# A change to a kernel

A Trainium2 kernel in raw Bass. Each change is traced through the code before it is run; then its result is given, and at the end why.

## The inputs

From the reference program:

~~~python
kernel_name = 'mk_recurrent_d2_jaxref_r8_0e2e03'
~~~

The reference program's inputs, by name, type and shape:

~~~text
L0_attn_x: float32 [32, 256, 128]
L0_attn_Wg_w: float32 [128, 128]
L0_attn_Wg_b: float32 [128]
L0_attn_Wr_w: float32 [128, 128]
L0_attn_Wr_b: float32 [128]
L0_attn_Wk_w: float32 [128, 128]
L0_attn_Wk_b: float32 [128]
L0_attn_Wv_w: float32 [128, 128]
L0_attn_Wv_b: float32 [128]
L0_attn_Wo_w: float32 [128, 128]
L0_attn_Wo_b: float32 [128]
L0_attn_mg: float32 [128]
L0_attn_mr: float32 [128]
L0_attn_mk: float32 [128]
L0_attn_mv: float32 [128]
L0_attn_w: float32 [16, 8]
L0_attn_u: float32 [16, 8]
L0_ffn_W1: float32 [8, 128, 512]
L0_ffn_b1: float32 [8, 512]
L0_ffn_W2: float32 [8, 512, 128]
L0_ffn_b2: float32 [8, 128]
L1_attn_Wqkv: float32 [384, 128]
L1_attn_Wproj: float32 [128, 128]
L1_attn_bproj: float32 [128]
L1_ffn_gate_w: float32 [8, 128]
L1_ffn_gate_b: float32 [8]
L1_ffn_w1: float32 [8, 128, 128]
L1_ffn_b1: float32 [8, 128]
L1_ffn_w2: float32 [8, 128, 128]
L1_ffn_b2: float32 [8, 128]
L1_ffn_w3: float32 [8, 128, 128]
L1_ffn_b3: float32 [8, 128]
~~~

## The kernel

This version passes the check below. Parts that the changes do not touch are left out, as marked.

~~~python
import concourse.bass as bass
from concourse import mybir
from contextlib import ExitStack
P = 128
TB = 4
NT = TB * P
SEQ = 256
NSEQ = NT // SEQ
H, HD = 16, 8
E = 8
FF = 512
FC = FF // P
EPS = 1e-5
C_MIX = 0
C_BR, C_BK, C_BV, C_U, C_W = 4, 5, 6, 7, 8
C_LB1 = 9
C_LB2 = C_LB1 + E
C_BG = C_LB2 + E
NCOL = C_BG + 1
PE_AV = (0, 2)
G_, R_, K_, V_ = 0, 1, 2, 3
MIXED = (R_, G_)
RW = P + 1
NU = 6
class Signal:
    def __init__(self, sem, per, start=0):
        self.sem, self.per, self.start = sem, per, start
    def at(self, i, n):
        return i * self.per + (n + self.start)
class Chain:
    def __init__(self, eng, sem):
        self.eng, self.sem, self.base, self.n, self.i, self.per, self.first = eng, sem, 0, 0, 0, 0, 0
    def enter(self, i, per, start=0):
        self.base += self.n
        self.first = start * per
        self.i, self.per, self.n = i, per, 0
    def leave(self, blocks):
        assert self.n == self.per, f"chain: {self.n} steps, not {self.per}"
        self.base += blocks * self.per
        self.i, self.per, self.n, self.first = 0, 0, 0, 0
    def add(self, ins):
        ins.then_inc(self.sem, 1)
        self.n += 1
        return ins
    def link(self, ins):
        self.add(ins)
        self.eng.wait_ge(self.sem, self.i * self.per + (self.base + self.n - self.first))
def two_layers(nc, x, w4, wo, w1b, w2, wqkv, wproj, gate, l1, l2, l3, cols, rows, b2, b3, consts, out):
    fp = mybir.dt.float32
    i32 = mybir.dt.int32
    ALU = mybir.AluOpType
    ACT = mybir.ActivationFunctionType
    X = mybir.AxisListType.X
    ntok = x.shape[0]
    NTILE = ntok // P
    NB = ntok // NT
    NTL = -(-(NTILE + E - 1) // NU) * NU
    NONE = 1 << 24
    WB = FF + FC
    xs = nc.dram_tensor("xs", [NTL * P, RW], fp).ap()
    gs = nc.dram_tensor("gs", [ntok, P], fp).ap()
    ctx = ExitStack()
    with ctx:
        def sb(name, shape, dt=fp):
            return ctx.enter_context(nc.sbuf_tensor(name, shape, dt))
        def bank(name):
            return ctx.enter_context(nc.psum_tensor(name, [P, 512], fp))
        def sem(name):
            return ctx.enter_context(nc.semaphore(name))
        def signal(name, per=1, start=0):
            return Signal(sem(name), per, start)
        x_all = sb("x_all", [P, NTILE, P])
# ... lines 73 to 95 left out
        gateb_bc = rows_sb[:, 2 * P:2 * P + E]
# ... lines 97 to 103 left out
        center = sb("center", [P, P])
# ... lines 105 to 109 left out
        WORK = 16384
        work = sb("work", [P, WORK])
        used = [0]
        def part(n):
            used[0] += n
            assert used[0] <= WORK
            return work[:, used[0] - n:used[0]]
        def lay(ap, pat, **kw):
            return ap.rearrange(pat, **kw)
        banks = [bank(f"bank{n}") for n in range(8)]
# ... lines 120 to 137 left out
        th = [part(NT) for _ in range(2)]
# ... lines 139 to 141 left out
        v1, kv, acc, wkv, rw, sq, o, oT = (part(NT) for _ in range(8))
# ... lines 143 to 155 left out
        prod = part(H * H * HD)
        av = [part(H * H * HD) for _ in range(2)]
        S = [part(H * H) for _ in range(2)]
        A = [part(H * H) for _ in range(2)]
        mx = [part(H) for _ in range(2)]
        den, rden = part(TB * H), part(TB * H)
        red = part(P)
        o1, oT1, th1, gy = (part(NT) for _ in range(4))
        y = [part(NT) for _ in range(2)]
        ysc = [part(NT) for _ in range(2)]
        h1s = [part(NT) for _ in range(2)]
        gw = [lay(part(TB * E), "p (j e) -> p j e", j=TB) for _ in range(5)]
        cw_ = [lay(part(TB * E), "p (j e) -> p j e", j=TB) for _ in range(2)]
        sm = [part(TB) for _ in range(4)]
        nmr_all, hbp = part(NTILE), part(P)
# ... lines 171 to 178 left out
        dve_own, act_own = sem("dve_own"), sem("act_own")
# ... lines 180 to 194 left out
        a_rw = signal("a_rw")
        a_th = signal("a_th")
        a_c = signal("a_c")
# ... lines 198 to 201 left out
        a_oTp = signal("a_oTp")
        a_oT = signal("a_oT")
# ... lines 204 to 222 left out
        b_lgs = signal("b_lgs")
        b_ex = signal("b_ex")
        b_cw = signal("b_cw")
# ... lines 226 to 234 left out
        b_av = signal("b_av", TB)
        b_avp = signal("b_avp", max(1, len(PE_AV)))
        b_avr = signal("b_avr", max(1, TB - len(PE_AV)))
        b_of = signal("b_of", TB)
        b_oTp = signal("b_oTp")
# ... lines 240 to 252 left out
        def hid(n, e, edge=False):
            if n == 1:
                return 1 if edge else 2 * e
            return 2 * e + 3 - edge
        def tiles(i):
            return bass.ds(i * TB, TB)
        def tile_of(i, j):
            return bass.ds(i * TB + j, 1)
        def col(n):
            return cols_sb[:, n:n + 1]
        def byt(ap):
            return ap.rearrange("p (j d) -> p j d", j=TB)
        def byseq(ap):
            return ap.rearrange("p (b t) -> p b t", b=NSEQ)
        def av_summed(t):
            pe = [u for u in range(TB) if u in PE_AV]
            no = [u for u in range(TB) if u not in PE_AV]
            return (b_avp, pe.index(t) + 1) if t in pe else (b_avr, no.index(t) + 1)
        block = ctx.enter_context(nc.Block())
        NX = 4
        CH = NTILE // NX
# ... lines 274 to 276 left out
        NI = NTL // NU
        W_ALL, WB_ALL, WE_ALL = 16 * 8, 16 * 7, 16 * 3
# ... lines 279 to 320 left out
        def _(pool):
# ... lines 322 to 324 left out
            nc.gpsimd.memset(fill, 0.0)
            nc.gpsimd.iota(tid[:, :], pattern=[[P, NTILE]], base=0, channel_multiplier=1).then_inc(tid_ready, 1)
            nc.gpsimd.drain()
            nc.gpsimd.memset(fill[:, :, P:RW].bitcast(i32), NONE).then_inc(fill_ready, 1)
            pool.wait_ge(fill_done, 16 * (NTL // 9))
            def scatter(n, p):
                pool.wait_ge(a_xn.sem, a_xn.at(n, 1))
                pool.sem_inc(pool_turn, 1)
                for j in range(TB):
                    nc.gpsimd.indirect_dma_start(xs, bass.IndirectOffsetOnAxis(idx[p][:, j:j + 1], 0), xnrow[p][:, j, :], None).then_inc(a_scat[p], 16)
            def add_bias(n):
                pool.wait_ge(a_se.sem, a_se.at(n, 1))
                nc.gpsimd.tensor_tensor(s_all[:, tiles(n), :], s_all[:, tiles(n), :], bo_bc.unsqueeze(1).to_broadcast([P, TB, P]), ALU.add).then_inc(a_bo.sem, 1)
            def differences(n, p, first=False):
                pool.wait_ge(a_xnT.sem, a_xnT.at(n, 1))
                if not first:
                    pool.wait_ge(a_mix.sem, a_mix.at(n, 0))
                nc.gpsimd.tensor_tensor(byseq(diff), xnT[p][:, :, 1:SEQ + 1], xnT[p][:, :, 0:SEQ], ALU.subtract).then_inc(a_d.sem, 1)
            scatter(0, 0)
            differences(0, 0, first=True)
            scatter(1, 1)
            differences(1, 1)
            scatter(2, 0)
            differences(2, 0)
            scatter(3, 1)
# ... lines 350 to 358 left out
            with pool.Fori(0, NI) as i:
                for u in range(NU):
                    pool.wait_ge(e_g.sem, e_g.at(i * NU + u, 1))
                    pool.sem_inc(pool_turn, 1)
                    nc.gpsimd.indirect_dma_start(gs, bass.IndirectOffsetOnAxis(xsb[u][:, P:RW].bitcast(i32), 0), gout[u], None,
                                                 bounds_check=ntok - 1, oob_is_err=False).then_inc(e_sc[u], 16)
            for c in range(NX):
                pool.wait_ge(sg_ready, c + 1)
                c_ = slice(c * CH, (c + 1) * CH)
                nc.gpsimd.tensor_tensor(x_all[:, c_, :], x_all[:, c_, :], s_all[:, c_, :], ALU.add).then_inc(x1_ready, 1)
            def weigh_v(i, t, first):
                pool.wait_ge(b_a.sem, b_a.at(i, t + 1))
                s_, n = av_summed((t + 2) % TB)
                if t >= 2:
                    pool.wait_ge(s_.sem, s_.at(i, n))
                elif not first:
                    pool.wait_ge(s_.sem, s_.at(i, n - s_.per))
                a_b = A[t % 2].rearrange("p (h g) -> p g h", h=H).unsqueeze(3).to_broadcast([P, H, H, HD])
                v_b = kvs[:, t, :, HD:2 * HD].unsqueeze(2).to_broadcast([P, H, H, HD])
                nc.gpsimd.tensor_tensor(av[t % 2].rearrange("p (g h d) -> p g h d", g=H, h=H), a_b, v_b, ALU.mult).then_inc(b_av.sem, 1)
            def add_expert(i, p, e):
                if e == 0:
                    pool.wait_ge(b_yi.sem, b_yi.at(i, 1))
                else:
                    pool.wait_ge(b_ya.sem, b_ya.at(i, e))
                pool.wait_ge(b_ys.sem, b_ys.at(i, e + 1))
                nc.gpsimd.tensor_tensor(y[p], y[p], ysc[e % 2], ALU.add).then_inc(b_ya.sem, 1)
            def add_x(i):
                pool.wait_ge(b_sp.sem, b_sp.at(i, 1))
                nc.gpsimd.tensor_tensor(byt(sp1), byt(sp1), hbp.unsqueeze(1).to_broadcast([P, TB, P]), ALU.add).then_inc(b_sb.sem, 1)
                pool.wait_ge(b_sb.sem, b_sb.at(i, 1))
                pool.wait_ge(b_gy.sem, b_gy.at(i, 1))
                nc.gpsimd.tensor_tensor(fin, sp1, gy, ALU.mult).then_inc(b_fin.sem, 1)
                pool.wait_ge(b_fin.sem, b_fin.at(i, 1))
                pool.wait_ge(out_done, i * 16 + 16)
                nc.gpsimd.tensor_tensor(obuf[:, :, :], byt(fin), x_all[:, tiles(i), :], ALU.add).then_inc(b_out.sem, 1)
            def layer1(i, p, first=False):
                if not first:
                    add_expert(i - 1, 1 - p, 7)
                weigh_v(i, 0, first)
                add_expert(i, p, 0)
                for t in range(1, TB):
                    add_expert(i, p, 2 * t - 1)
                    weigh_v(i, t, first)
                    add_expert(i, p, 2 * t)
                if not first:
                    add_x(i - 1)
# ... lines 406 to 413 left out
        def _(act):
# ... lines 415 to 423 left out
            av_(rstd_all[:, :], mv_all[:, :, 1], ACT.Sqrt, bias=eps1[:, 0:1]).then_inc(sd_ready, 1)
            def copy_xnT(n, p):
                act.wait_ge(a_xT.sem, a_xT.at(n, 1))
                tp = banks[0][:, :].rearrange("p (b t) -> p b t", b=NSEQ)
                av_(xnT[p][:, :, 1:SEQ + 1], tp, ACT.Copy)
                av_(xnT[p][:, :, 0:1], tp[:, :, SEQ - 1:SEQ], ACT.Copy).then_inc(a_xnT.sem, 1)
            def values0(n):
                act.wait_ge(a_proj.sem, a_proj.at(n, 1))
                av_(v1, banks[1][:, :], ACT.Identity, bias=col(C_BV)).then_inc(a_v.sem, 1)
            def gate0(n, p):
                act.wait_ge(a_proj.sem, a_proj.at(n, 4))
                av_(th[p], banks[4][:, :], ACT.Tanh, bias=hbg[:, :], scale=0.5).then_inc(a_th.sem, 1)
            def out0(n):
                act.wait_ge(a_s.sem, a_s.at(n, 1))
                av_(s_all[:, tiles(n), :], byt(banks[6][:, :]), ACT.Copy).then_inc(a_se.sem, 1)
            def block0(i, p, first=False, left=3):
                act.wait_ge(a_c.sem, a_c.at(i, 1))
                av_(sq, banks[5][:, :], ACT.Square).then_inc(a_sq.sem, 1)
                if left >= 2:
                    copy_xnT(i + 2, p)
                act.wait_ge(a_vs.sem, a_vs.at(i, 1))
                av_(sd, vs, ACT.Sqrt, bias=eps1[:, 1:2], scale=4.0 / HD).then_inc(a_sd.sem, 1)
                if left >= 1:
                    values0(i + 1)
                if not first:
                    out0(i - 1)
                if left >= 1:
                    gate0(i + 1, 1 - p)
# ... lines 452 to 463 left out
            def rows_T(k, b):
                act.wait_ge(e_T.sem, e_T.at(k, 1))
                av_(xsT[b], banks[0][:, b * P:(b + 1) * P], ACT.Copy).then_inc(e_xs.sem, 1)
            def tile0(k, u, first=False, last=False):
                b = u % 2
                act.wait_ge(e_h.sem, e_h.at(k, 1))
# ... lines 470 to 489 left out
            av_(rstd_all[:, :], mv_all[:, :, 1], ACT.Sqrt, bias=eps1[:, 0:1]).then_inc(sd2_ready, 1)
            def normalise1(i, first=False):
                if not first:
                    act.wait_ge(b_xT.sem, b_xT.at(i, 0))
                for j in range(TB):
                    t = tile_of(i, j)
                    r = av_(xn1[:, j, :], x_all[:, t, :], ACT.Identity, scale=rstd_all[:, t], bias=nmr_all[:, t])
                r.then_inc(b_xn.sem, 1)
            def copy_sp(i):
                act.wait_ge(b_s.sem, b_s.at(i, 1))
                act.wait_ge(b_fin.sem, b_fin.at(i, 0))
                av_(sp1, banks[3][:, :], ACT.Copy, scale=0.5).then_inc(b_sp.sem, 1)
            def relu_hidden(i, n, e, edge=False):
                k = hid(n, e, edge)
                act.wait_ge(b_h.sem, b_h.at(i, k))
                av_((h1s, h2s)[n - 1][e % 2][:, :], banks[4 + k % 2][:, :], ACT.Relu,
                    bias=col((C_LB1, C_LB2)[n - 1] + e)).then_inc(b_hs.sem, 1)
            def weigh_expert(i, p, e):
                act.wait_ge(b_y.sem, b_y.at(i, e + 1))
                act.wait_ge(b_ya.sem, b_ya.at(i, e - 1))
                for j in range(TB):
                    r = av_(ysc[e % 2][:, j * P:(j + 1) * P], banks[6][:, j * P:(j + 1) * P], ACT.Copy, scale=cw_[p][:, j, e:e + 1])
                r.then_inc(b_ys.sem, 1)
            def hidden_step(i, e, last=False):
                if e < E - 1:
                    relu_hidden(i, 1, e + 1)
                elif not last:
                    relu_hidden(i + 1, 1, 0)
                relu_hidden(i, 2, e, last)
            def expert_step(i, p, e, first=False, last=False):
                hidden_step(i, e, last)
                if e:
                    weigh_expert(i, p, e - 1)
                elif not first:
                    weigh_expert(i - 1, 1 - p, E - 1)
            def exps(i, t):
                act.wait_ge(b_sc.sem, b_sc.at(i, t + 1))
                av_(A[t % 2], S[t % 2], ACT.Exp, scale=0.125).then_inc(b_a.sem, 1)
            def copy_kv(i, t, first):
                act.wait_ge(b_qkvp.sem, b_qkvp.at(i, t + 1))
                if not first:
                    act.wait_ge(b_av.sem, b_av.at(i, t + 1 - TB))
                av_(kvs[:, t], banks[1 + t % 2][:, 0:3 * P].rearrange("p (h c) -> p h c", h=H)[:, :, HD:3 * HD], ACT.Copy).then_inc(b_kv.sem, 1)
            def copy_xT(i, p):
                act.wait_ge(b_xT.sem, b_xT.at(i, 1))
                av_(xT[p], banks[0][:, :], ACT.Copy).then_inc(b_xq.sem, 1)
            def copy_oT(i):
                act.wait_ge(b_oTp.sem, b_oTp.at(i, 1))
                av_(oT1, banks[0][:, :], ACT.Copy).then_inc(b_oT.sem, 1)
            def tanh1(i, p):
                act.wait_ge(b_ya.sem, b_ya.at(i, E))
                av_(th1, y[p], ACT.Tanh, scale=0.5).then_inc(b_th.sem, 1)
            def start_y(i, p):
                act.wait_ge(b_y0.sem, b_y0.at(i, 1))
                av_(y[p], banks[3][:, :], ACT.Copy).then_inc(b_yi.sem, 1)
            def copy_wT(i):
                act.wait_ge(b_cwTp.sem, b_cwTp.at(i, 1))
                av_(wT[:, :], banks[3][0:E, :], ACT.Copy).then_inc(b_cwT.sem, 1)
            def exp_gate(i):
                act.wait_ge(b_lgs.sem, b_lgs.at(i, 1))
                av_(gw[1], gw[0], ACT.Exp).then_inc(b_ex.sem, 1)
            def layer1(i, p, first=False, last=False):
                copy_kv(i, 1, first)
                expert_step(i, p, 0, first)
                hidden_step(i, 1)
                copy_wT(i)
                weigh_expert(i, p, 0)
                exps(i, 0)
                start_y(i, p)
                copy_kv(i, 2, first)
                expert_step(i, p, 2)
                if not first:
                    tanh1(i - 1, 1 - p)
                    copy_oT(i - 1)
                if not last:
                    normalise1(i + 1)
                exps(i, 1)
                expert_step(i, p, 3)
                copy_kv(i, 3, first)
                if not last:
                    copy_xT(i + 1, 1 - p)
                expert_step(i, p, 4)
                exps(i, 2)
                if not first:
                    copy_sp(i - 1)
                expert_step(i, p, 5)
                if not last:
                    copy_kv(i + 1, 0, False)
                    exp_gate(i + 1)
                expert_step(i, p, 6)
                exps(i, 3)
                expert_step(i, p, 7, last=last)
# ... lines 582 to 597 left out
        def _(dve):
# ... lines 599 to 605 left out
            def stats(c):
                with dve.Fori(c * CH // 8, (c + 1) * CH // 8) as i:
                    for j in range(8):
                        t = bass.ds(i * 8 + j, 1)
                        v.bn_stats(st_all[:, t, :], x_all[:, t, :])
# ... lines 611 to 640 left out
            def last_biases0():
                link(v.tensor_tensor(b2p[:, :, :], b2_bc[:, 0:E, :], b2_bc[:, 1:E + 1, :], ALU.add))
                link(v.tensor_scalar(b2p[:, :, :], b2p[:, :, :], 0.5, None, ALU.mult))
            def routing():
# ... lines 645 to 659 left out
                full = [P, NTILE, E]
                v.tensor_tensor(oh3, iota.unsqueeze(1).to_broadcast(full), c_0.unsqueeze(2).to_broadcast(full), ALU.is_equal).then_inc(onehot_ready, 1)
                weights0()
                dve.wait_ge(counts_done, 1)
# ... lines 664 to 687 left out
            def rows0(n, p, before):
                if before is not None:
                    dve.wait_ge(a_scat[p], before * (16 * TB))
                    dve.wait_ge(a_xT.sem, a_xT.at(n - 1, 0))
                link(v.tensor_copy(idx[p], pos_i[:, tiles(n)]))
                v.tensor_copy(xnrow[p][:, :, P:RW].bitcast(i32), tid[:, tiles(n)].unsqueeze(2))
                for j in range(TB):
                    t = tile_of(n, j)
                    last = v.tensor_scalar(xnrow[p][:, j, 0:P], x_all[:, t, :], mv_all[:, t, 0], rstd_all[:, t], ALU.subtract, ALU.mult)
                last.then_inc(a_xn.sem, 1)
            def kv0(n):
                dve.wait_ge(a_v.sem, a_v.at(n, 1))
                dve.wait_ge(a_proj.sem, a_proj.at(n, 2))
                link(v.scalar_tensor_tensor(kv, banks[2][:, :], col(C_BK), v1, ALU.add, ALU.mult))
            def wkv0(n):
                for b in range(NSEQ):
                    s_ = slice(b * SEQ, (b + 1) * SEQ)
                    last = v.tensor_tensor_scan(acc[:, s_], decay[:, :], kv[:, s_], 0.0, ALU.mult, ALU.add)
                link(last)
                link(v.scalar_tensor_tensor(wkv, kv, col(C_U), acc, ALU.mult, ALU.add))
                dve.wait_ge(a_proj.sem, a_proj.at(n, 3))
                v.scalar_tensor_tensor(rw, banks[3][:, :], col(C_BR), wkv, ALU.add, ALU.mult).then_inc(a_rw.sem, 1)
            def mix0(n, p):
                dve.wait_ge(a_d.sem, a_d.at(n, 1))
                for m in MIXED:
                    last = v.scalar_tensor_tensor(byseq(mix[m][p]), byseq(diff), col(C_MIX + m), xnT[p][:, :, 0:SEQ], ALU.mult, ALU.add)
                last.then_inc(a_mix.sem, 1)
            def block0(i, p, before, first=False, left=3):
                dve.wait_ge(a_sq.sem, a_sq.at(i, 1))
                v.tensor_reduce(vs, sq.rearrange("p (h d) -> p h d", d=HD), X, ALU.add).then_inc(a_vs.sem, 1)
                if left >= 3:
                    rows0(i + 3, 1 - p, before)
                dve.wait_ge(a_sd.sem, a_sd.at(i, 1))
                link(v.reciprocal(rh, sd))
                v.tensor_tensor(o.rearrange("p (h d) -> p h d", d=HD), banks[5][:, :].rearrange("p (h d) -> p h d", d=HD),
                                rh.unsqueeze(2).to_broadcast([P, TB * H, HD]), ALU.mult).then_inc(a_o.sem, 1)
                if left >= 1:
                    kv0(i + 1)
                    wkv0(i + 1)
                if left >= 2:
                    dve.wait_ge(a_proj.sem, a_proj.at(i, 4))
                    mix0(i + 2, p)
                dve.wait_ge(a_oTp.sem, a_oTp.at(i, 1))
                dve.wait_ge(a_th.sem, a_th.at(i, 1))
                v.scalar_tensor_tensor(oT, th[p], 1.0, banks[7][:, :], ALU.add, ALU.mult).then_inc(a_oT.sem, 1)
            dve.wait_ge(tid_ready, 1)
            rows0(0, 0, None)
            rows0(1, 1, None)
            mix0(0, 0)
            mix0(1, 1)
            last_biases0()
            rows0(2, 0, 1)
            kv0(0)
            wkv0(0)
            block0(0, 0, 1, first=True)
            with dve.Fori(0, (NB - 4) // 2) as r:
                own.enter(r, 2 * 5)
                for p in (1, 0):
# ... lines 746 to 749 left out
            def class_weights(k, b):
                c = dve.value_load(tcls[0:1, bass.ds(k, 1)], min_val=0, max_val=E - 1)
                v.tensor_copy(wc[b], w1x[:, bass.ds(c, 2), :]).then_inc(e_wc.sem, 1)
            def outputs0(k, b):
                c = dve.value_load(tcls[0:1, bass.ds(k, 1)], min_val=0, max_val=E - 1)
                dve.wait_ge(e_y.sem, e_y.at(k, 1))
                v.scalar_tensor_tensor(ye[b].unsqueeze(1), banks[6 + b][:, 0:P].unsqueeze(1), 0.5, b2p[:, bass.ds(c, 1), :], ALU.mult, ALU.add).then_inc(e_yv.sem, 1)
            def silu0(k, u):
                b = u % 2
                dve.wait_ge(e_th.sem, e_th.at(k, 1))
                v.scalar_tensor_tensor(gout[u], the[b], 1.0, ye[b], ALU.add, ALU.mult).then_inc(e_g.sem, 1)
            def tile0(k, u, first=False, copy=True):
                b = u % 2
                dve.wait_ge(e_h.sem, e_h.at(k, 2))
# ... lines 764 to 771 left out
                    class_weights(k + 2, b)
                if not first:
                    silu0(k - 1, (u - 1) % NU)
            dve.wait_ge(we_in, WE_ALL)
            dve.wait_ge(a_se.sem, a_se.at(NB, 0))
            for p in range(2):
                dve.wait_ge(a_scat[p], NB // 2 * 16 * TB)
# ... lines 779 to 801 left out
            link(v.reciprocal(rstd_all[:, :], rstd_all[:, :]))
            v.tensor_scalar(hbp[:, :], bp_bc, 0.5, None, ALU.mult)
            v.scalar_tensor_tensor(nmr_all[:, :], mv_all[:, :, 0], -1.0, rstd_all[:, :], ALU.mult, ALU.mult).then_inc(norm_ready, 1)
            def scores(i, t):
                dve.wait_ge(b_kv.sem, b_kv.at(i, t + 1))
                q_b = banks[1 + t % 2][:, 0:3 * P].rearrange("p (h c) -> p h c", h=H)[:, :, 0:HD].unsqueeze(2).to_broadcast([P, H, H, HD])
                k_b = kvs[:, t, :, 0:HD].unsqueeze(1).to_broadcast([P, H, H, HD])
                v.tensor_tensor(prod.rearrange("p (h g d) -> p h g d", h=H, g=H), q_b, k_b, ALU.mult).then_inc(b_qk.sem, 1)
                dve.wait_ge(b_qk.sem, b_qk.at(i, t + 1))
                s3 = S[t % 2].rearrange("p (h g) -> p h g", h=H)
                link(v.tensor_reduce(S[t % 2], prod.rearrange("p (s d) -> p s d", d=HD), X, ALU.add))
                link(v.tensor_reduce(mx[t % 2], s3, X, ALU.max))
                v.tensor_tensor(s3, s3, mx[t % 2].unsqueeze(2).to_broadcast([P, H, H]), ALU.subtract).then_inc(b_sc.sem, 1)
            def denominators(i, t):
                dve.wait_ge(b_a.sem, b_a.at(i, t + 1))
                t_ = slice(t * H, (t + 1) * H)
                link(v.tensor_reduce(den[:, t_], A[t % 2].rearrange("p (h g) -> p h g", h=H), X, ALU.add))
                link(v.reciprocal(rden[:, t_], den[:, t_]))
            def heads_out(i, t):
                s_, n = av_summed(t)
                if t in PE_AV:
                    dve.wait_ge(s_.sem, s_.at(i, n))
                    src = banks[7][:, t * P:(t + 1) * P]
                else:
                    dve.wait_ge(b_av.sem, b_av.at(i, t + 1))
                    v.tensor_reduce(red, av[t % 2].rearrange("p (g o) -> p o g", g=H), X, ALU.add).then_inc(b_avr.sem, 1)
                    dve.wait_ge(s_.sem, s_.at(i, n))
                    src = red
                v.tensor_tensor(o1[:, t * P:(t + 1) * P].rearrange("p (h d) -> p h d", d=HD), src.rearrange("p (h d) -> p h d", d=HD),
                                rden[:, t * H:(t + 1) * H].unsqueeze(2).to_broadcast([P, H, HD]), ALU.mult).then_inc(b_of.sem, 1)
            lg, ex, pr, oh, sc = gw
            m_, r_, z_, z2 = sm
            rv = rev.unsqueeze(1).to_broadcast([P, TB, E])
            def b_(a):
                return a.unsqueeze(2).to_broadcast([P, TB, E])
            def logits(i):
                dve.wait_ge(b_lg.sem, b_lg.at(i, 1))
                link(v.tensor_tensor(lg, banks[0][:, 0:TB * E].rearrange("p (j e) -> p j e", j=TB),
                                     gateb_bc.unsqueeze(1).to_broadcast([P, TB, E]), ALU.add))
                link(v.tensor_reduce(m_, lg, X, ALU.max))
                v.tensor_tensor(lg, lg, b_(m_), ALU.subtract).then_inc(b_lgs.sem, 1)
            def routed(i, p, first=False):
                dve.wait_ge(b_ex.sem, b_ex.at(i, 1))
                link(v.tensor_reduce(z_, ex, X, ALU.add))
                link(v.reciprocal(z2, z_))
                link(v.tensor_tensor(pr, ex, b_(z2), ALU.mult))
                link(v.tensor_reduce(m_, pr, X, ALU.max))
                link(v.tensor_tensor(oh, pr, b_(m_), ALU.is_equal))
                link(v.tensor_tensor(sc, oh, rv, ALU.mult))
                link(v.tensor_reduce(r_, sc, X, ALU.max))
                link(v.tensor_tensor(oh, rv, b_(r_), ALU.is_equal))
                link(v.scalar_tensor_tensor(ex, oh, -2.0, pr, ALU.mult, ALU.add))
                link(v.tensor_reduce(m_, ex, X, ALU.max))
                link(v.tensor_tensor(lg, ex, b_(m_), ALU.is_equal))
                link(v.tensor_tensor(sc, lg, rv, ALU.mult))
                link(v.tensor_reduce(r_, sc, X, ALU.max))
                link(v.tensor_tensor(lg, rv, b_(r_), ALU.is_equal))
                if not first:
                    dve.wait_ge(b_ys.sem, b_ys.at(i, -E))
                link(v.tensor_tensor(oh, oh, b_(pr[:, :, 0]), ALU.mult))
                link(v.tensor_tensor(lg, lg, b_(pr[:, :, 1]), ALU.mult))
                v.tensor_tensor(cw_[p], oh, lg, ALU.add).then_inc(b_cw.sem, 1)
            def gated(i, p):
                dve.wait_ge(b_th.sem, b_th.at(i, 1))
                dve.wait_ge(b_fin.sem, b_fin.at(i, 0))
                v.scalar_tensor_tensor(gy, th1, 1.0, y[p], ALU.add, ALU.mult).then_inc(b_gy.sem, 1)
            def layer1(i, p, first=False, last=False):
                if not first:
                    heads_out(i - 1, 2)
                scores(i, 0)
                if not first:
                    denominators(i - 1, 3)
                    heads_out(i - 1, 3)
                scores(i, 1)
                denominators(i, 0)
                if not first:
                    gated(i - 1, 1 - p)
                    dve.wait_ge(b_oTp.sem, b_oTp.at(i - 1, 1))
                heads_out(i, 0)
                scores(i, 2)
                denominators(i, 1)
                if not last:
                    logits(i + 1)
                heads_out(i, 1)
                scores(i, 3)
                denominators(i, 2)
                if not last:
                    routed(i + 1, 1 - p, first)
            logits(0)
            routed(0, 0, True)
            layer1(0, 0, first=True)
            with dve.Fori(0, (NB - 2) // 2) as r:
                own.enter(r, 2 * (16 + 2 + 4 * TB))
                layer1(r * 2 + 1, 1)
                layer1(r * 2 + 2, 0)
            own.leave((NB - 2) // 2)
            layer1(NB - 1, 1, last=True)
            heads_out(NB - 1, 2)
            denominators(NB - 1, 3)
            heads_out(NB - 1, 3)
            gated(NB - 1, 1)
        @block.tensor
        def _(pe):
            mm = nc.tensor.matmul
            def tr(src, done, dst=0):
                for j in range(TB):
                    last = nc.tensor.transpose(banks[dst][:, j * P:(j + 1) * P], src[:, j, :], ident[:, :])
                last.then_inc(done.sem, 1)
            def token_major(dst, src, rhs, done):
                for j in range(TB):
                    last = mm(dst[:, j * P:(j + 1) * P], src[:, j * P:(j + 1) * P], rhs, start=True, stop=True)
                last.then_inc(done.sem, 1)
            pe.wait_ge(w_in, W_ALL)
            pe.wait_ge(onehot_ready, 1)
            mm(banks[1][:, :], below[:, :], onehot, start=True, stop=True)
            mm(banks[2][:, :], ones[:, 0:P], onehot, start=True, stop=True).then_inc(counts_done, 1)
            def rows_T0(n, p):
                pe.wait_ge(a_xn.sem, a_xn.at(n, 1))
                tr(xnrow[p][:, :, 0:P], a_xT)
            def project0(n, p, first=False):
                pe.wait_ge(a_xnT.sem, a_xnT.at(n, 1))
                for m, b in ((V_, 1), (K_, 2), (R_, 3), (G_, 4)):
                    dst = banks[b][:, :].rearrange("p (b t) -> p b t", b=NSEQ)
                    if m == G_ and not first:
                        pe.wait_ge(a_th.sem, a_th.at(n, 0))
                    if m in MIXED:
                        pe.wait_ge(a_mix.sem, a_mix.at(n, 1))
                        mm(dst, w4_sb[:, m, :], byseq(mix[m][p]), start=True, stop=True).then_inc(a_proj.sem, 1)
                    else:
                        mm(dst, wm[:, m, 0, :], xnT[p][:, :, 1:SEQ + 1], start=True, stop=False)
                        mm(dst, wm[:, m, 1, :], xnT[p][:, :, 0:SEQ], start=False, stop=True).then_inc(a_proj.sem, 1)
            def out_w0(n):
                pe.wait_ge(a_oT.sem, a_oT.at(n, 1))
                pe.wait_ge(a_se.sem, a_se.at(n, 0))
                token_major(banks[6], oT, wo_sb[:, :], a_s)
            def block0(i, p, first=False, left=3):
                pe.wait_ge(a_rw.sem, a_rw.at(i, 1))
                token_major(banks[5], rw, center[:, :], a_c)
                if left >= 2:
                    pe.wait_ge(a_xnT.sem, a_xnT.at(i + 1, 1))
                    rows_T0(i + 2, p)
                if not first:
                    out_w0(i - 1)
                if left >= 1:
                    project0(i + 1, 1 - p)
                pe.wait_ge(a_o.sem, a_o.at(i, 1))
                tr(byt(o), a_oTp, 7)
# ... lines 949 to 961 left out
            def rows_T1(k, ku, loads):
                pe.wait_ge(e_ld[ku], loads * 16)
                b = ku % 2
                nc.tensor.transpose(banks[0][:, b * P:(b + 1) * P], xsb[ku][:, 0:P], ident[:, :]).then_inc(e_T.sem, 1)
            def hidden0(k, ku):
                b = ku % 2
                pe.wait_ge(e_xs.sem, e_xs.at(k, 1))
                pe.wait_ge(e_wc.sem, e_wc.at(k, 1))
                for e in range(2):
                    for c in range(FC):
                        last = mm(banks[2 + 2 * b + e][:, c * P:(c + 1) * P], wc[b][:, e, c * P:(c + 1) * P], xsT[b], start=True, stop=True)
                    last.then_inc(e_h.sem, 1)
# ... lines 974 to 984 left out
            pe.wait_ge(we_in, WE_ALL)
            def tile0(k, u, loads, left=2):
                if left >= 1:
                    hidden0(k + 1, (u + 1) % NU)
                if left >= 2:
                    rows_T1(k + 2, (u + 2) % NU, loads + (u + 2) // NU)
                out0(k, u)
# ... lines 992 to 1000 left out
            for u in range(NU):
                tile0(NTL - NU + u, u, NI, NU - 1 - u)
            def hidden1(i, p, n, e, edge=False):
                k = hid(n, e, edge)
                pe.wait_ge(b_hs.sem, b_hs.at(i, k - 2))
                mm(banks[4 + k % 2][:, :], l_sb[n - 1][:, e, :], xT[p] if n == 1 else h1s[e % 2], start=True, stop=True).then_inc(b_h.sem, 1)
            def out1(i, e, last=False):
                pe.wait_ge(b_hs.sem, b_hs.at(i, hid(2, e, last)))
                pe.wait_ge(b_ys.sem, b_ys.at(i, e))
                token_major(banks[6], h2s[e % 2], l_sb[2][:, e, :], b_y)
            def hidden_step(i, p, e, last=False):
                if e < E - 1:
                    hidden1(i, p, 1, e + 1)
                elif not last:
                    hidden1(i + 1, 1 - p, 1, 0)
                hidden1(i, p, 2, e, last)
            def expert_step(i, p, e, first=False, last=False):
                hidden_step(i, p, e, last)
                if e:
                    out1(i, e - 1)
                elif not first:
                    out1(i - 1, E - 1)
            def qkv1(i, p, t, first=False):
                if not first:
                    pe.wait_ge(b_qk.sem, b_qk.at(i, t - 1))
                mm(banks[1 + t % 2][:, 0:3 * P], xT[p][:, t * P:(t + 1) * P], wqkv_sb[:, :], start=True, stop=True).then_inc(b_qkvp.sem, 1)
            def gate1(i, p):
                pe.wait_ge(b_xq.sem, b_xq.at(i, 1))
                for j in range(TB):
                    last = mm(banks[0][:, j * E:(j + 1) * E], xT[p][:, j * P:(j + 1) * P], gate_sb[:, :], start=True, stop=True)
                last.then_inc(b_lg.sem, 1)
            def next_T(i):
                pe.wait_ge(b_xn.sem, b_xn.at(i, 1))
                tr(xn1, b_xT)
# ... lines 1035 to 1043 left out
            def heads_T(i):
                pe.wait_ge(b_of.sem, b_of.at(i + 1, 0))
                tr(byt(o1), b_oTp)
            def project(i):
                pe.wait_ge(b_oT.sem, b_oT.at(i, 1))
                token_major(banks[3], oT1, wproj_sb[:, :], b_s)
            def weights_T(i, p):
                pe.wait_ge(b_cw.sem, b_cw.at(i, 1))
                for j in range(TB):
                    r = nc.tensor.transpose(banks[3][0:E, j * P:(j + 1) * P], cw_[p][:, j, :], ident[:, :])
                r.then_inc(b_cwTp.sem, 1)
            def biases(i):
                pe.wait_ge(b_cwT.sem, b_cwT.at(i, 1))
                token_major(banks[3], wT, b3_sb[:, :], b_y0)
            def layer1(i, p, first=False, last=False):
                qkv1(i, p, 1, first)
                expert_step(i, p, 0, first)
                if not first:
                    sum_heads(i - 1, 3)
                hidden_step(i, p, 1)
                weights_T(i, p)
                out1(i, 0)
                qkv1(i, p, 2)
                biases(i)
                expert_step(i, p, 2)
                if not first:
                    heads_T(i - 1)
                sum_heads(i, 0, first)
                expert_step(i, p, 3)
                qkv1(i, p, 3)
                if not last:
                    if not first:
                        pe.wait_ge(b_oT.sem, b_oT.at(i - 1, 1))
                    next_T(i + 1)
                expert_step(i, p, 4)
                if not last:
                    gate1(i + 1, 1 - p)
                sum_heads(i, 1)
                if not first:
                    project(i - 1)
                expert_step(i, p, 5)
                if not last:
                    qkv1(i + 1, 1 - p, 0)
                expert_step(i, p, 6)
                sum_heads(i, 2)
                expert_step(i, p, 7, last=last)
# ... lines 1090 to 1103 left out
def kernel(**inputs):
# ... lines 1105 to 1138 left out
    args = [nc.dram_tensor("in_" + n, v.shape, _mybir.dt.from_np(v.dtype), kind="ExternalInput").ap() for n, v in arrays.items()]
    out = nc.dram_tensor("out_0", arrays["x"].shape, _mybir.dt.float32, kind="ExternalOutput").ap()
# ... lines 1141 to 1144 left out
~~~

## The check

Each version is built for the chip and then run in the instruction-level simulator with its race detector on. The run must end, and the outputs must be finite and agree with the reference within bounds. A version can fail by a data race, a semaphore race, a deadlock, NaN or inf, wrong values, a read of memory that it has not written, or a refusal by the build. The simulator fills memory that was never written with NaN and refuses most reads of bytes that still belong to an earlier tile.

## Change 1, to the kernel above

~~~diff
--- before.py
+++ after.py
@@ -41,10 +41,9 @@
     def add(self, ins):
         ins.then_inc(self.sem, 1)
         self.n += 1
-        return ins
+        return self.i * self.per + (self.base + self.n - self.first)
     def link(self, ins):
-        self.add(ins)
-        self.eng.wait_ge(self.sem, self.i * self.per + (self.base + self.n - self.first))
+        self.eng.wait_ge(self.sem, self.add(ins))
 def two_layers(nc, x, w4, wo, w1b, w2, wqkv, wproj, gate, l1, l2, l3, cols, rows, b2, b3, consts, out):
     fp = mybir.dt.float32
     i32 = mybir.dt.int32
@@ -164,7 +163,8 @@
         y = [part(NT) for _ in range(2)]
         ysc = [part(NT) for _ in range(2)]
         h1s = [part(NT) for _ in range(2)]
-        gw = [lay(part(TB * E), "p (j e) -> p j e", j=TB) for _ in range(5)]
+        gw = [lay(part(TB * E), "p (j e) -> p j e", j=TB) for _ in range(6)]
+        p01 = lay(part(TB * 2), "p (j e) -> p j e", j=TB)
         cw_ = [lay(part(TB * E), "p (j e) -> p j e", j=TB) for _ in range(2)]
         sm = [part(TB) for _ in range(4)]
         nmr_all, hbp = part(NTILE), part(P)
@@ -340,10 +340,10 @@
                 if not first:
                     pool.wait_ge(a_mix.sem, a_mix.at(n, 0))
                 nc.gpsimd.tensor_tensor(byseq(diff), xnT[p][:, :, 1:SEQ + 1], xnT[p][:, :, 0:SEQ], ALU.subtract).then_inc(a_d.sem, 1)
+            differences(0, 0, first=True)
             scatter(0, 0)
-            differences(0, 0, first=True)
+            differences(1, 1)
             scatter(1, 1)
-            differences(1, 1)
             scatter(2, 0)
             differences(2, 0)
             scatter(3, 1)
@@ -437,10 +437,10 @@
                 act.wait_ge(a_s.sem, a_s.at(n, 1))
                 av_(s_all[:, tiles(n), :], byt(banks[6][:, :]), ACT.Copy).then_inc(a_se.sem, 1)
             def block0(i, p, first=False, left=3):
+                if left >= 2:
+                    copy_xnT(i + 2, p)
                 act.wait_ge(a_c.sem, a_c.at(i, 1))
                 av_(sq, banks[5][:, :], ACT.Square).then_inc(a_sq.sem, 1)
-                if left >= 2:
-                    copy_xnT(i + 2, p)
                 act.wait_ge(a_vs.sem, a_vs.at(i, 1))
                 av_(sd, vs, ACT.Sqrt, bias=eps1[:, 1:2], scale=4.0 / HD).then_inc(a_sd.sem, 1)
                 if left >= 1:
@@ -724,21 +724,20 @@
                 if left >= 1:
                     kv0(i + 1)
                     wkv0(i + 1)
+                dve.wait_ge(a_oTp.sem, a_oTp.at(i, 1))
+                dve.wait_ge(a_th.sem, a_th.at(i, 1))
+                v.scalar_tensor_tensor(oT, th[p], 1.0, banks[7][:, :], ALU.add, ALU.mult).then_inc(a_oT.sem, 1)
                 if left >= 2:
                     dve.wait_ge(a_proj.sem, a_proj.at(i, 4))
                     mix0(i + 2, p)
-                dve.wait_ge(a_oTp.sem, a_oTp.at(i, 1))
-                dve.wait_ge(a_th.sem, a_th.at(i, 1))
-                v.scalar_tensor_tensor(oT, th[p], 1.0, banks[7][:, :], ALU.add, ALU.mult).then_inc(a_oT.sem, 1)
             dve.wait_ge(tid_ready, 1)
             rows0(0, 0, None)
             rows0(1, 1, None)
             mix0(0, 0)
-            mix0(1, 1)
-            last_biases0()
             rows0(2, 0, 1)
             kv0(0)
             wkv0(0)
+            mix0(1, 1)
             block0(0, 0, 1, first=True)
             with dve.Fori(0, (NB - 4) // 2) as r:
                 own.enter(r, 2 * 5)
@@ -772,6 +771,7 @@
                     class_weights(k + 2, b)
                 if not first:
                     silu0(k - 1, (u - 1) % NU)
+            last_biases0()
             dve.wait_ge(we_in, WE_ALL)
             dve.wait_ge(a_se.sem, a_se.at(NB, 0))
             for p in range(2):
@@ -802,102 +802,203 @@
             link(v.reciprocal(rstd_all[:, :], rstd_all[:, :]))
             v.tensor_scalar(hbp[:, :], bp_bc, 0.5, None, ALU.mult)
             v.scalar_tensor_tensor(nmr_all[:, :], mv_all[:, :, 0], -1.0, rstd_all[:, :], ALU.mult, ALU.mult).then_inc(norm_ready, 1)
-            def scores(i, t):
+            own_at = {}
+            def product(i, t):
                 dve.wait_ge(b_kv.sem, b_kv.at(i, t + 1))
                 q_b = banks[1 + t % 2][:, 0:3 * P].rearrange("p (h c) -> p h c", h=H)[:, :, 0:HD].unsqueeze(2).to_broadcast([P, H, H, HD])
                 k_b = kvs[:, t, :, 0:HD].unsqueeze(1).to_broadcast([P, H, H, HD])
                 v.tensor_tensor(prod.rearrange("p (h g d) -> p h g d", h=H, g=H), q_b, k_b, ALU.mult).then_inc(b_qk.sem, 1)
+            def scores(i, t):
                 dve.wait_ge(b_qk.sem, b_qk.at(i, t + 1))
+                own_at["scores"] = own.add(v.tensor_reduce(S[t % 2], prod.rearrange("p (s d) -> p s d", d=HD), X, ALU.add))
+            def maxima(i, t):
+                dve.wait_ge(dve_own, own_at["scores"])
+                own_at["maxima"] = own.add(v.tensor_reduce(mx[t % 2], S[t % 2].rearrange("p (h g) -> p h g", h=H), X, ALU.max))
+            def less_maxima(i, t):
+                dve.wait_ge(dve_own, own_at["maxima"])
                 s3 = S[t % 2].rearrange("p (h g) -> p h g", h=H)
-                link(v.tensor_reduce(S[t % 2], prod.rearrange("p (s d) -> p s d", d=HD), X, ALU.add))
-                link(v.tensor_reduce(mx[t % 2], s3, X, ALU.max))
                 v.tensor_tensor(s3, s3, mx[t % 2].unsqueeze(2).to_broadcast([P, H, H]), ALU.subtract).then_inc(b_sc.sem, 1)
             def denominators(i, t):
                 dve.wait_ge(b_a.sem, b_a.at(i, t + 1))
-                t_ = slice(t * H, (t + 1) * H)
-                link(v.tensor_reduce(den[:, t_], A[t % 2].rearrange("p (h g) -> p h g", h=H), X, ALU.add))
-                link(v.reciprocal(rden[:, t_], den[:, t_]))
+                own_at["den"] = own.add(v.tensor_reduce(den[:, t * H:(t + 1) * H], A[t % 2].rearrange("p (h g) -> p h g", h=H), X, ALU.add))
+            def inverses(i, t):
+                dve.wait_ge(dve_own, own_at["den"])
+                own_at["rden"] = own.add(v.reciprocal(rden[:, t * H:(t + 1) * H], den[:, t * H:(t + 1) * H]))
+            def sum_av(i, t):
+                if t not in PE_AV:
+                    dve.wait_ge(b_av.sem, b_av.at(i, t + 1))
+                    v.tensor_reduce(red, av[t % 2].rearrange("p (g o) -> p o g", g=H), X, ALU.add).then_inc(b_avr.sem, 1)
             def heads_out(i, t):
                 s_, n = av_summed(t)
-                if t in PE_AV:
-                    dve.wait_ge(s_.sem, s_.at(i, n))
-                    src = banks[7][:, t * P:(t + 1) * P]
-                else:
-                    dve.wait_ge(b_av.sem, b_av.at(i, t + 1))
-                    v.tensor_reduce(red, av[t % 2].rearrange("p (g o) -> p o g", g=H), X, ALU.add).then_inc(b_avr.sem, 1)
-                    dve.wait_ge(s_.sem, s_.at(i, n))
-                    src = red
+                dve.wait_ge(s_.sem, s_.at(i, n))
+                src = banks[7][:, t * P:(t + 1) * P] if t in PE_AV else red
                 v.tensor_tensor(o1[:, t * P:(t + 1) * P].rearrange("p (h d) -> p h d", d=HD), src.rearrange("p (h d) -> p h d", d=HD),
                                 rden[:, t * H:(t + 1) * H].unsqueeze(2).to_broadcast([P, H, HD]), ALU.mult).then_inc(b_of.sem, 1)
-            lg, ex, pr, oh, sc = gw
+            lg, ex, first_, second, low, eq = gw
             m_, r_, z_, z2 = sm
             rv = rev.unsqueeze(1).to_broadcast([P, TB, E])
             def b_(a):
                 return a.unsqueeze(2).to_broadcast([P, TB, E])
             def logits(i):
                 dve.wait_ge(b_lg.sem, b_lg.at(i, 1))
-                link(v.tensor_tensor(lg, banks[0][:, 0:TB * E].rearrange("p (j e) -> p j e", j=TB),
-                                     gateb_bc.unsqueeze(1).to_broadcast([P, TB, E]), ALU.add))
-                link(v.tensor_reduce(m_, lg, X, ALU.max))
+                own_at["lg"] = own.add(v.tensor_tensor(lg, banks[0][:, 0:TB * E].rearrange("p (j e) -> p j e", j=TB),
+                                                       gateb_bc.unsqueeze(1).to_broadcast([P, TB, E]), ALU.add))
+            def max_logit():
+                dve.wait_ge(dve_own, own_at["lg"])
+                own_at["m"] = own.add(v.tensor_reduce(m_, lg, X, ALU.max))
+            def less_max_logit():
+                dve.wait_ge(dve_own, own_at["m"])
                 v.tensor_tensor(lg, lg, b_(m_), ALU.subtract).then_inc(b_lgs.sem, 1)
-            def routed(i, p, first=False):
+            def first_1(i):
+                dve.wait_ge(b_lgs.sem, b_lgs.at(i, 1))
+                own_at["f1"] = own.add(v.scalar_tensor_tensor(eq, lg, 0.0, rv, ALU.is_equal, ALU.mult))
+            def first_2():
+                dve.wait_ge(dve_own, own_at["f1"])
+                own_at["f2"] = own.add(v.tensor_reduce(r_, eq, X, ALU.max))
+            def first_3():
+                dve.wait_ge(dve_own, own_at["f2"])
+                own_at["f3"] = own.add(v.tensor_tensor(first_, rv, b_(r_), ALU.is_equal))
+            def second_1(i):
+                dve.wait_ge(dve_own, own_at["f3"])
                 dve.wait_ge(b_ex.sem, b_ex.at(i, 1))
-                link(v.tensor_reduce(z_, ex, X, ALU.add))
-                link(v.reciprocal(z2, z_))
-                link(v.tensor_tensor(pr, ex, b_(z2), ALU.mult))
-                link(v.tensor_reduce(m_, pr, X, ALU.max))
-                link(v.tensor_tensor(oh, pr, b_(m_), ALU.is_equal))
-                link(v.tensor_tensor(sc, oh, rv, ALU.mult))
-                link(v.tensor_reduce(r_, sc, X, ALU.max))
-                link(v.tensor_tensor(oh, rv, b_(r_), ALU.is_equal))
-                link(v.scalar_tensor_tensor(ex, oh, -2.0, pr, ALU.mult, ALU.add))
-                link(v.tensor_reduce(m_, ex, X, ALU.max))
-                link(v.tensor_tensor(lg, ex, b_(m_), ALU.is_equal))
-                link(v.tensor_tensor(sc, lg, rv, ALU.mult))
-                link(v.tensor_reduce(r_, sc, X, ALU.max))
-                link(v.tensor_tensor(lg, rv, b_(r_), ALU.is_equal))
+                own_at["s1"] = own.add(v.scalar_tensor_tensor(low, first_, -2.0, ex, ALU.mult, ALU.add))
+            def second_2():
+                dve.wait_ge(dve_own, own_at["s1"])
+                own_at["s2"] = own.add(v.tensor_reduce(m_, low, X, ALU.max))
+            def second_3():
+                dve.wait_ge(dve_own, own_at["s2"])
+                own_at["s3"] = own.add(v.tensor_tensor(eq, low, b_(m_), ALU.is_equal))
+            def second_4():
+                dve.wait_ge(dve_own, own_at["s3"])
+                own_at["s4"] = own.add(v.tensor_tensor(eq, eq, rv, ALU.mult))
+            def second_5():
+                dve.wait_ge(dve_own, own_at["s4"])
+                own_at["s5"] = own.add(v.tensor_reduce(r_, eq, X, ALU.max))
+            def second_6():
+                dve.wait_ge(dve_own, own_at["s5"])
+                own_at["s6"] = own.add(v.tensor_tensor(second, rv, b_(r_), ALU.is_equal))
+            def exp_sum():
+                own_at["z"] = own.add(v.tensor_reduce(z_, ex, X, ALU.add))
+            def inverse_exp_sum():
+                dve.wait_ge(dve_own, own_at["z"])
+                own_at["z2"] = own.add(v.reciprocal(z2, z_))
+            def probabilities():
+                dve.wait_ge(dve_own, own_at["z2"])
+                own_at["p01"] = own.add(v.tensor_tensor(p01, ex[:, :, 0:2], z2.unsqueeze(2).to_broadcast([P, TB, 2]), ALU.mult))
+            def first_weight():
+                dve.wait_ge(dve_own, own_at["p01"])
+                v.tensor_tensor(first_, first_, b_(p01[:, :, 0]), ALU.mult)
+            def second_weight():
+                dve.wait_ge(dve_own, own_at["s6"])
+                own_at["w"] = own.add(v.tensor_tensor(second, second, b_(p01[:, :, 1]), ALU.mult))
+            def expert_weights(i, p, first=False):
                 if not first:
                     dve.wait_ge(b_ys.sem, b_ys.at(i, -E))
-                link(v.tensor_tensor(oh, oh, b_(pr[:, :, 0]), ALU.mult))
-                link(v.tensor_tensor(lg, lg, b_(pr[:, :, 1]), ALU.mult))
-                v.tensor_tensor(cw_[p], oh, lg, ALU.add).then_inc(b_cw.sem, 1)
+                dve.wait_ge(dve_own, own_at["w"])
+                v.tensor_tensor(cw_[p], first_, second, ALU.add).then_inc(b_cw.sem, 1)
             def gated(i, p):
                 dve.wait_ge(b_th.sem, b_th.at(i, 1))
                 dve.wait_ge(b_fin.sem, b_fin.at(i, 0))
                 v.scalar_tensor_tensor(gy, th1, 1.0, y[p], ALU.add, ALU.mult).then_inc(b_gy.sem, 1)
+            def route(i, p, first=False):
+                first_1(i)
+                first_2()
+                first_3()
+                second_1(i)
+                exp_sum()
+                second_2()
+                inverse_exp_sum()
+                second_3()
+                probabilities()
+                second_4()
+                first_weight()
+                second_5()
+                second_6()
+                second_weight()
+                expert_weights(i, p, first)
             def layer1(i, p, first=False, last=False):
                 if not first:
+                    sum_av(i - 1, 2)
                     heads_out(i - 1, 2)
+                product(i, 0)
+                if not first:
+                    denominators(i - 1, 3)
                 scores(i, 0)
                 if not first:
-                    denominators(i - 1, 3)
+                    inverses(i - 1, 3)
+                maxima(i, 0)
+                less_maxima(i, 0)
+                if not first:
+                    sum_av(i - 1, 3)
                     heads_out(i - 1, 3)
+                product(i, 1)
+                denominators(i, 0)
                 scores(i, 1)
-                denominators(i, 0)
+                inverses(i, 0)
+                maxima(i, 1)
+                less_maxima(i, 1)
+                if not first:
+                    dve.wait_ge(b_oTp.sem, b_oTp.at(i - 1, 1))
+                sum_av(i, 0)
+                heads_out(i, 0)
+                product(i, 2)
+                denominators(i, 1)
+                scores(i, 2)
+                inverses(i, 1)
+                maxima(i, 2)
                 if not first:
                     gated(i - 1, 1 - p)
-                    dve.wait_ge(b_oTp.sem, b_oTp.at(i - 1, 1))
-                heads_out(i, 0)
-                scores(i, 2)
-                denominators(i, 1)
+                less_maxima(i, 2)
+                sum_av(i, 1)
                 if not last:
                     logits(i + 1)
                 heads_out(i, 1)
+                if not last:
+                    max_logit()
+                product(i, 3)
+                if not last:
+                    less_max_logit()
+                denominators(i, 2)
                 scores(i, 3)
-                denominators(i, 2)
-                if not last:
-                    routed(i + 1, 1 - p, first)
+                if not last:
+                    first_1(i + 1)
+                maxima(i, 3)
+                if not last:
+                    first_2()
+                less_maxima(i, 3)
+                if not last:
+                    first_3()
+                inverses(i, 2)
+                if not last:
+                    second_1(i + 1)
+                    exp_sum()
+                    second_2()
+                    inverse_exp_sum()
+                    second_3()
+                    probabilities()
+                    second_4()
+                    first_weight()
+                    second_5()
+                    second_6()
+                    second_weight()
+                    expert_weights(i + 1, 1 - p, first)
             logits(0)
-            routed(0, 0, True)
+            max_logit()
+            less_max_logit()
+            route(0, 0, True)
             layer1(0, 0, first=True)
             with dve.Fori(0, (NB - 2) // 2) as r:
-                own.enter(r, 2 * (16 + 2 + 4 * TB))
+                own.enter(r, 2 * (4 * TB + 15))
                 layer1(r * 2 + 1, 1)
                 layer1(r * 2 + 2, 0)
             own.leave((NB - 2) // 2)
             layer1(NB - 1, 1, last=True)
+            sum_av(NB - 1, 2)
+            denominators(NB - 1, 3)
             heads_out(NB - 1, 2)
-            denominators(NB - 1, 3)
+            inverses(NB - 1, 3)
+            sum_av(NB - 1, 3)
+            dve.wait_ge(dve_own, own_at["rden"])
             heads_out(NB - 1, 3)
             gated(NB - 1, 1)
         @block.tensor
@@ -935,11 +1036,11 @@
                 pe.wait_ge(a_se.sem, a_se.at(n, 0))
                 token_major(banks[6], oT, wo_sb[:, :], a_s)
             def block0(i, p, first=False, left=3):
-                pe.wait_ge(a_rw.sem, a_rw.at(i, 1))
-                token_major(banks[5], rw, center[:, :], a_c)
                 if left >= 2:
                     pe.wait_ge(a_xnT.sem, a_xnT.at(i + 1, 1))
                     rows_T0(i + 2, p)
+                pe.wait_ge(a_rw.sem, a_rw.at(i, 1))
+                token_major(banks[5], rw, center[:, :], a_c)
                 if not first:
                     out_w0(i - 1)
                 if left >= 1:
~~~

### Trace

1. Hunks in order:
   - `Chain.add` returns its count, and `link` uses it.
   - `gw` grows to six parts and `p01` is new (40 floats in `work`).
   - Pool: `differences` comes before `scatter` for n=0,1.
   - Act `block0`: `copy_xnT` comes first (bank 0, `xnT[p]`).
   - DVE `block0`: `oT` comes before `mix0`. `mix0(1,1)` moves after `wkv0(0)`, and `last_biases0` moves later.
   - DVE layer 1: scores, denominators, heads and routing are split and interleaved with `own_at` waits. `per` and the epilogue change.
   - PE `block0`: `rows_T0` comes before the `a_rw` wait and bank 5.

2. Does the returned count equal the old one? `add` increments `n`, then returns `i*per + base + n - first`, the expression `link` had. No value changes.

3. Does `per` match? One layer has 4 scores, 4 maxima, 4 den and 4 rden, which is 16 = `4 * TB`. Routing has lg, m, f1-f3, s1-s6, z, z2, p01 and w, which is 15. Two layers give 62 = `2 * (4 * TB + 15)`. Every `own_at` key is set in a trip before it is waited on there, and again after `leave`, so no stale loop register is used.

4. Can the Pool prologue block? `differences(0)` needs `a_xnT` 1, fed by `rows0(0)`, which needs no scatter. `scatter(0)` follows, then `differences(1)` needs `a_mix.at(1,0)` = 1 from `mix0(0,0)`. `rows0(2,0,1)` needs `a_scat[0]` at 64, and `scatter(0)` is already ahead of `differences(1)`. `differences(2)` needs `a_mix` 2 from `mix0(1,1)`, now after `wkv0(0)`. That needs projection 0, which needs only mix 0. No cycle shows; the middle Pool loop and the Act/PE prologues are partly left out.

5. Can `copy_xnT(i+2, p)` overwrite `xnT[p]` while tile i is still read? It waits for `a_xT` of i+2. In a block trip, PE issued `project0(i)` earlier, and the Trainium skill, "TensorE: Matmul & The Clock Gate", says matmuls complete in program order. `project0(i)` had waited for `a_mix.at(i, 1)`, covering the DVE and Pool readers. Bank 0 is guarded by `a_xnT.at(i + 1, 1)`. Banks 1-3 are rewritten by `project0(i+1)`, still after `a_rw.at(i, 1)`.

6. DVE `oT` before `mix0`: `a_oTp(i)` needs `project0(i+1)`, whose mixes come from `mix0(i+1)` in the previous block, or from the prologue for i=0. It never needs `mix0(i+2)`. Its counts stay at five links per block. `last_biases0` writes `b2p` before `outputs0` can run; where `b2_bc` lives is left out.

7. Do the split routing steps compute the same choice? `eq = (lg == 0) * rv` marks the maxima, since lg has its maximum subtracted. `low = -2*first_ + ex` puts the first pick at about -1 while the others are at least 0. Weights use `p01 = ex[:, :, 0:2] * z2`, matching the old `pr[:, :, 0]` and `pr[:, :, 1]`. `second_1` waits for `b_ex` before `exp_sum` reads ex. `first_weight` has no increment, but `expert_weights` waits for "w", a later instruction on a strict FIFO engine. All operands are SBUF fp32 and legal on VectorE. The added 160 bytes per partition cannot be summed against `WORK` from the printed lines.

8. Do buffer reuses stay ordered?
   - S[0]: `scores(i,2)` follows `denominators(i,0)`, which waits for `b_a.at(i,1)`. S[1]: `scores(i,3)` follows `denominators(i,1)`.
   - A[0]: `exps(i,2)` waits for `less_maxima(i,2)`, after `heads_out(i,0)`, so Pool and DVE reads are finished. A[1]: `sum_av(i,1)` precedes `less_maxima(i,3)`.
   - o1: the `b_oTp.at(i-1,1)` wait remains before `heads_out(i,0)`.
   - y[1-p]: `gated(i-1)` precedes `expert_weights(i+1)`, which gates the next `start_y`.

9. Can denominators before scores deadlock? `denominators(i,0)` waits for `exps(i,0)`, fed by `less_maxima(i,0)`, already issued. Act's steps before that exp need `copy_kv(i,1)` (`b_qk` of the previous tile) and `b_cw(i)`, both given. `denominators(i,2)` needs `less_maxima(i,2)`, also already issued. `gated(i-1)` needs `tanh1`, which Act places before `exps(i,1)`. No cycle appears.

10. Is each `rden` write waited for before `heads_out` reads it? The old `denominators` linked the reciprocal; the new `inverses` only adds, so a later wait has to cover it.
   - t=0: `inverses(i,0)` takes count k, `maxima(i,1)` takes k+1, and `less_maxima` waits for k+1. Covered.
   - t=1: `maxima(i,2)` and its wait in `less_maxima(i,2)` cover it.
   - t=3 in a middle trip: `inverses(i-1,3)` then `maxima(i,0)`, whose count is waited for before `heads_out(i-1,3)`. Covered.
   - t=2 in a non-last layer: `inverses(i,2)`, then s1, and `second_2` waits for s1. Covered.

11. t=2 in the last layer: `layer1(NB - 1, 1, last=True)` skips all routing, so its final DVE instruction is `inverses(i, 2)`, writing `rden[:, 32:48]` with an unawaited increment, count n. Next, `sum_av(NB-1,2)` emits nothing because 2 is in `PE_AV`. `denominators(NB - 1, 3)` waits for `b_a.at(i, 4)` only and writes `den`. Then `heads_out(NB - 1, 2)` waits for `b_avp` and reads `rden[:, 32:48]`. The first later `dve_own` wait is in `inverses(NB - 1, 3)`, after that read.

12. Could `b_a` or `b_avp` carry the order? `b_a.at(NB-1,4)` comes from `exps(i,3)`, which waits for `less_maxima(i,3)`, issued before `inverses(i,2)`. `b_avp` follows the Pool product for t=2, which rests on `b_a.at(i,3)`, also earlier than the reciprocal. The body of `sum_heads` is left out, but the one increment on this reciprocal is to `dve_own`, and no instruction completing after it signals before the read. The Trainium skill, "VectorE: DVE Perf Modes", says that the DRAIN after every DVE op does not make a same-engine read-after-write safe. Its measurement says one intervening DVE op removes the stale value, and `denominators` intervenes. That bears on the value seen, while no semaphore edge exists for a race detector. The t=3 read does get `dve.wait_ge(dve_own, own_at["rden"])`.

13. Weighing: counts, routing arithmetic, buffer reuse and queue order all closed. The one open access is the t=2 `rden` read in the epilogue, missing its edge on every schedule. The forecast is a data race reported there. The remaining doubt is whether the detector accepts DVE order with an intervening instruction.

Verdict before the run: it fails with a data race (chance of passing: 22 in 100).

### Result

The version failed with a data race.

~~~text
RaceCondition: Single-core race (core 0)
READ(work) without proper synchronization with prior op WRITE(work) which is DVE instruction #1753, but this READ is only synchronized with DVE instructions through #1752.
Prior Instruction I-4761 : DVE Reciprocal wait:S[dve_own]>=620 out=[dt.float32@work_set+9856:[[16384, 128], [1, 16]]] in=[dt.float32@work_set+9792:[[16384, 128], [1, 16]]]  update:S[dve_own]++1
Current Instruction I-4765 : DVE TensorTensor wait:S[b_avp]>=32 out=[dt.float32@work_set+10272:[[16384, 128], [1, 128]]] in=[dt.float32@bank7_set+256:[[512, 128], [1, 128]], dt.float32@work_set+9856:[[16384, 128], [1, 16], [0, 8]]] op=AluOpType.mult  update:S[b_of]++1
~~~

## Trying a fix

Steps 11 and 12 found this. The write, I-4761, is `inverses(NB - 1, 2)` at `work` 9856; the read, I-4765, is `heads_out(NB - 1, 2)`, whose only wait is `b_avp` 32. A wait on `own_at["rden"]` must precede that call, as for t=3.

~~~diff
--- before.py
+++ after.py
@@ -996,4 +996,5 @@
             sum_av(NB - 1, 2)
             denominators(NB - 1, 3)
+            dve.wait_ge(dve_own, own_at["rden"])
             heads_out(NB - 1, 2)
             inverses(NB - 1, 3)
~~~

At the new wait `own_at["rden"]` still holds the count of the t=2 reciprocal, so the read gains its missing edge. The increment of `denominators(NB - 1, 3)` is not counted, but it follows the counted ones on the same engine, as the increment of `scores` does at the wait in `inverses`. No count or space changes. What remains is a fault later in the epilogue or a wrong value that the race hid; neither shows in the printed lines. Chance of passing: 91 in 100.

The patched version passed the check.

The run confirms the cause and, in the simulator, that the single added wait closes the race and that no second fault was behind it; the patched version was not run on a chip. The patch cures the fault: the read now follows the reciprocal's completion. It gives up no reordering of the change, since `denominators(NB - 1, 3)` still comes between the two. The wait could equally stand before `denominators(NB - 1, 3)`.

## Why change 1 failed

The rule comes from the message, which asks for a synchronised edge even between two instructions of one engine, and from the Trainium skill, "VectorE: DVE Perf Modes", which says that the DRAIN after every DVE op does not make such a read safe. Before the change `link(v.reciprocal(...))` waited at once.

On a chip, the same page measured that one intervening DVE op removes the stale read, and the t=3 reduce in `denominators` intervenes. Harm is therefore unlikely; not run.

The trace in hindsight. Steps 11 and 12 decided it, and their conclusion holds. One phrase of step 12 goes too far: the reduce of `denominators(NB - 1, 3)` completes after the reciprocal and does increment `dve_own`; it carries no order to the read because nothing waits for that increment before it. Step 3's "and again after `leave`" is not true of every key: the last layer skips the routing, so the routing keys are not set again, and nothing waits for them there. A side remark is also false: step 7 says that all operands are SBUF, but `logits`, counted in the routing by step 3, reads `banks[0]`, which is PSUM. One PSUM tensor input is legal on VectorE and the old code read it too, so the verdict does not rest on it. Recounting confirms 16 + 15 = 31 counts per layer and 62 per trip, the 160 added bytes, and `rden[:, 32:48]`. The result settles the doubt in step 13: the detector does not accept DVE queue order with an instruction in between. It also settles the doubt over the left-out `sum_heads` body in step 12: the wait for `b_avp` brings no edge from the reciprocal. The patched version settles, in the simulator, the doubts resting on left-out lines: the `WORK` total in step 7, the middle Pool loop and the prologues in step 4, and `b2_bc` in step 6.

To carry over. When a write that was awaited at once becomes an increment whose order is carried by a later wait of interleaved work, check the peeled last layer and epilogue, where that interleaved work is skipped.
